# A change to a kernel

A Trainium2 kernel in raw Bass. Each change is traced through the code before it is run; then its result is given, and at the end why.

## The kernel

This version passes the check below. Parts that the changes do not touch are left out, as marked.

~~~python
from contextlib import ExitStack
import concourse.bass as bass
from concourse import mybir
def adaln_ssm_moe_kernel(nc, x_in, win_in, bin_in, bp_in, cp_in, dp_in, wout_in, bout_in, wr_in, br_in,
                         w1_in, b1_in, g1_in, be1_in, w2_in, b2_in, g2_in, be2_in, c_in, wmod_in, out):
    F32, F32R, BF16 = mybir.dt.float32, mybir.dt.float32r, mybir.dt.bfloat16
    I32, U32 = mybir.dt.int32, mybir.dt.uint32
    ALU = mybir.AluOpType
    ACT = mybir.ActivationFunctionType
    AX = mybir.AxisListType.X
    B, L, D = x_in.shape
    P = 128
    J = L // P
    T = B * L
    NT = T // P
    DI, NS = bp_in.shape
    CI = DI // P
    E, _, F = w1_in.shape
    CF = F // P
    TOPK = 2
    EPS = 1e-5
    DECAY = 0.9
    REGION = T + P
    EXPERT_TILES = TOPK * NT + E
    SPARE = E * REGION
    NSPARE = EXPERT_TILES - TOPK * NT
    ROW = D + 2
    NOWHERE = 65536.0
# ... lines 29 to 31 left out
    rows_d = nc.dram_tensor("expert_rows", (SPARE + NSPARE * P, ROW), F32, kind="Internal").ap()
    results_d = nc.dram_tensor("expert_results", (TOPK * T, D), F32, kind="Internal").ap()
    results_v = results_d.rearrange("(n p k) d -> p n (k d)", p=P, k=TOPK)
    gates_d = nc.dram_tensor("gate_b_rows", (1, B * D), F32, kind="Internal").ap()
    with ExitStack() as ctx:
        def sb(name, shape, dt=F32):
            return ctx.enter_context(nc.sbuf_tensor(name, shape, dt))
        def sem(name):
            return ctx.enter_context(nc.semaphore(name))
        bank = [ctx.enter_context(nc.psum_tensor(f"bank{n}", [P, 512], F32)) for n in range(8)]
        X = sb("X", [P, NT, D])
        W1 = sb("W1", [P, E, F])
        W2 = sb("W2", [P, E * CF, D])
        c2 = sb("c2", [P, E, D])
        g2 = sb("g2", [P, E, D])
        be2 = sb("be2", [P, E, D])
        gb_rows = sb("gb_rows", [P, B, D])
        win = sb("win", [P, DI])
# ... lines 50 to 54 left out
        wmod = sb("wmod", [P, 6 * D])
# ... lines 56 to 86 left out
        before = sb("before", [P, P], BF16)
# ... lines 88 to 103 left out
        st = [sb(f"st_{q}", [P, 2 * J, 6]) for q in range(2)]
        mv = [sb(f"mv_{q}", [P, 2 * J, 2]) for q in range(2)]
# ... lines 106 to 128 left out
        ones_e = sb("ones_e", [P, E])
        jump = sb("jump", [P, E])
        it_i = sb("it_i", [P, EXPERT_TILES], I32)
        it_f = sb("it_f", [P, EXPERT_TILES])
        past = sb("past", [P, E, EXPERT_TILES])
        hop = sb("hop", [P, E, EXPERT_TILES])
        tile_e = sb("tile_e", [P, EXPERT_TILES])
        tile_hop = sb("tile_hop", [P, EXPERT_TILES])
        tile_ei = sb("tile_ei", [P, EXPERT_TILES], I32)
        tile_row = sb("tile_row", [P, EXPERT_TILES], I32)
        hrow = [sb(f"hrow_{q}", [P, ROW]) for q in range(2)]
        h3T = [sb(f"h3T_{q}", [P, P]) for q in range(2)]
        r = h1T
        rT = h2T
        stf = [sb(f"stf_{q}", [P, 6]) for q in range(2)]
        mve = [sb(f"mve_{q}", [P, 2, 2]) for q in range(2)]
        sde = [sb(f"sde_{q}", [P, 2]) for q in range(2)]
        rse = [sb(f"rse_{q}", [P, 2]) for q in range(2)]
        v0 = [sb(f"v0_{q}", [P, D]) for q in range(2)]
        v = [sb(f"v_{q}", [P, D]) for q in range(2)]
        sty = [sb(f"sty_{q}", [P, 6]) for q in range(2)]
        vg = [sb(f"vg_{q}", [P, D]) for q in range(2)]
        y = [sb(f"y_{q}", [P, D]) for q in range(2)]
        targets = sb("targets", [P, EXPERT_TILES], I32)
        target = [sb(f"target_{q}", [P, 1], I32) for q in range(2)]
        gate = sb("gate", [P, TOPK, NT])
        SLOTS = 4
        y01 = [W1[:, :, :].rearrange("p e f -> p (e f)")[:, n * J * TOPK * D:(n + 1) * J * TOPK * D].rearrange(
            "p (j k) -> p j k", j=J) for n in range(SLOTS)]
        y0g = n1
        ysum = n2
        ygb = [t[:, :].rearrange("p (j d) -> p j d", j=J) for t in scan]
        XL = B // 2
        x_loaded = [sem(f"x_loaded{n}") for n in range(XL)]
        small_loaded = sem("small_loaded")
        mod_loaded = sem("mod_loaded")
        w1_loaded, w2_loaded, gains_loaded, rows_loaded = (
            sem("w1_loaded"), sem("w2_loaded"), sem("gains_loaded"), sem("rows_loaded"))
        b2_loaded = sem("b2_loaded")
        spare_stored = sem("spare_stored")
        pool_consts = sem("pool_consts")
        dve_setup, act_setup, pe_setup = sem("dve_setup"), sem("act_setup"), sem("pe_setup")
        gb_stored, gb_loaded, b1_stored = sem("gb_stored"), sem("gb_loaded"), sem("b1_stored")
        (n1_ready, t1_done, h1T_ready, xi0_done, xi1_done, xi0_ready, xi1_ready, z_done, u_done, skip_ready,
         scan_ready, mix_ready, mix_done) = [sem(n) for n in (
             "n1_ready", "t1_done", "h1T_ready", "xi0_done", "xi1_done", "xi0_ready", "xi1_ready", "z_done",
             "u_done", "skip_ready", "scan_ready", "mix_ready", "mix_done")]
        (x1_ready, n2_ready, t2_done, h2T_ready, back_done, logit_done, rows_ready, logit_ready, best_ready,
         besti_ready, hot_ready, hots_ready, carry_ready, rank_done, place_ready, placed_ready, slot_ready,
         hotsum_ready, ids_ready) = [sem(n) for n in (
             "x1_ready", "n2_ready", "t2_done", "h2T_ready", "back_done", "logit_done", "rows_ready", "logit_ready",
             "best_ready", "besti_ready", "hot_ready", "hots_ready", "carry_ready", "rank_done", "place_ready",
             "placed_ready", "slot_ready", "hotsum_ready", "ids_ready")]
        stats_ready, mv_ready, ve_ready, guess_ready, nm_ready = [sem(n) for n in (
            "stats_ready", "mv_ready", "ve_ready", "guess_ready", "nm_ready")]
        newton = [[sem(f"{what}{n}_ready") for what in ("sq", "hv", "rs")] for n in range(3)]
        spread_ready = sem("spread_ready")
        bias_done, means_done, c2_ready, w2_ready = sem("bias_done"), sem("means_done"), sem("c2_ready"), sem("w2_ready")
        rows_stored = [sem(f"rows_stored{q}") for q in range(2)]
        count_done, table_step, table_ready, padding_stored = (
            sem("count_done"), sem("table_step"), sem("table_ready"), sem("padding_stored"))
        hrow_loaded = [sem(f"hrow_loaded{q}") for q in range(2)]
        (t3_done, h3T_ready, h_done, r_ready, tr_done, rT_ready, y_done, stf_ready, v0_ready, v_ready, sty_ready,
         vg_ready, y_ready, targets_ready, target_ready) = [sem(n) for n in (
             "t3_done", "h3T_ready", "h_done", "r_ready", "tr_done", "rT_ready", "y_done", "stf_ready", "v0_ready",
             "v_ready", "sty_ready", "vg_ready", "y_ready", "targets_ready", "target_ready")]
        mve_ready, sde_ready, rse_ready = sem("mve_ready"), sem("sde_ready"), sem("rse_ready")
        results_stored = [sem(f"results_stored{q}") for q in range(2)]
        gate_ready = sem("gate_ready")
        y01_loaded = [sem(f"y01_loaded{n}") for n in range(SLOTS)]
        y0g_ready, ysum_ready, ygb_ready, o_ready = (
            sem("y0g_ready"), sem("ysum_ready"), sem("ygb_ready"), sem("o_ready"))
        out_stored = sem("out_stored")
        block = ctx.enter_context(nc.Block())
        HALF = EXPERT_TILES // 2
        PER = 16 * J * TOPK
        def on(i, n):
            return not isinstance(i, int) or 0 <= i < n
# ... lines 207 to 209 left out
        def norms(s):
            return slice(0 if on(s - 1, EXPERT_TILES) else 1, 2 if on(s - 4, EXPERT_TILES) else 1)
        def run(engine, step, first, loop, last):
            for s in range(first, loop[0]):
                step(s, s % 2, s // 2)
            with engine.Fori(loop[0] // 2, loop[1] // 2) as pair:
                step(pair * 2, 0, pair)
                step(pair * 2 + 1, 1, pair)
            for s in range(loop[1], last + 1):
                step(s, s % 2, s // 2)
        def run_tiles(name, engine, step, oldest):
            def one(s):
                return lambda k: engine.value_load(tile_ei[0:1, bass.ds(s + k, 1)], min_val=0, max_val=E - 1)
# ... lines 223 to 232 left out
        def tiles(b):
            return bass.ds(b * J, J)
        @block.sync
        def _(sp):
            sp.dma_start(c_sb[:], c_in).then_inc(mod_loaded, 16)
            sp.dma_start(wmod[:], wmod_in).then_inc(mod_loaded, 16)
            NX = NT // XL
            sp.dma_start(X[:, 0:NX, :], x_v[:, 0:NX, :]).then_inc(x_loaded[0], 16)
# ... lines 241 to 243 left out
            sp.dma_start(cp[:], cp_in).then_inc(small_loaded, 16)
            sp.dma_start(bcol[:], bin_in.rearrange("(c p) -> p c", p=P), allow_slow_non_contiguous=True).then_inc(small_loaded, 16)
            sp.dma_start(dcol[:], dp_in.rearrange("(c p) -> p c", p=P), allow_slow_non_contiguous=True).then_inc(small_loaded, 16)
            sp.dma_start(boutc[:], bout_in.rearrange("(p o) -> p o", o=1), allow_slow_non_contiguous=True).then_inc(small_loaded, 16)
            sp.dma_start(wr[:], wr_in).then_inc(small_loaded, 16)
            sp.dma_start(br[:], br_in.rearrange("(o e) -> o e", o=1).broadcast_to([P, E])).then_inc(small_loaded, 16)
            sp.dma_start(g1r[:], g1_in.rearrange("e (c p) -> (e c) p", p=P)).then_inc(gains_loaded, 16)
            sp.dma_start(be1r[:], be1_in.rearrange("e (c p) -> (e c) p", p=P)).then_inc(gains_loaded, 16)
            sp.dma_start(b1f[:], b1_in).then_inc(gains_loaded, 16)
            sp.dma_start(X[:, NX:2 * NX, :], x_v[:, NX:2 * NX, :]).then_inc(x_loaded[1], 16)
            def on_every_partition(src):
                return src.rearrange("(o e) d -> o e d", o=1).broadcast_to([P, E, D])
            sp.dma_start(c2[:], on_every_partition(b2_in)).then_inc(b2_loaded, 16)
            sp.dma_start(W2[:], w2_in.rearrange("e (c p) d -> p (e c) d", p=P)).then_inc(w2_loaded, 16)
            for n in range(2, XL):
                sp.dma_start(X[:, n * NX:(n + 1) * NX, :], x_v[:, n * NX:(n + 1) * NX, :]).then_inc(x_loaded[n], 16)
            sp.dma_start(g2[:], on_every_partition(g2_in)).then_inc(rows_loaded, 16)
            sp.dma_start(be2[:], on_every_partition(be2_in)).then_inc(rows_loaded, 16)
            sp.dma_start(W1[:], w1_in.rearrange("e p f -> p e f")).then_inc(w1_loaded, 16)
            sp.wait_ge(dve_setup, SETUP_GB)
            sp.dma_start(gates_d.rearrange("o (b d) -> (o b) d", b=B), gb_raw[:]).then_inc(gb_stored, 16)
            sp.wait_ge(gb_stored, 16)
            sp.dma_start(gb_rows[:], gates_d.rearrange("o (b d) -> o b d", b=B).broadcast_to([P, B, D])).then_inc(gb_loaded, 16)
            sp.wait_ge(dve_setup, SETUP_END)
            sp.wait_ge(act_setup, 2)
# ... lines 269 to 280 left out
            for q in range(2):
                sp.wait_ge(rows_stored[q], 16 * J * TOPK * (B // 2))
            def load_rows(i, q, first):
                start = sp.value_load(tile_row[0:1, bass.ds(i, 1)], min_val=0, max_val=SPARE + (NSPARE - 1) * P)
                if not first:
                    sp.wait_ge(t3_done, i - 1)
                    sp.wait_ge(targets_ready, i - 1)
                sp.dma_start(hrow[q][:], rows_d[bass.ds(start, P), :]).then_inc(hrow_loaded[q], 16)
# ... lines 289 to 295 left out
            def load_results(b, n):
                sp.dma_start(y01[n], results_v[:, tiles(b), :]).then_inc(y01_loaded[n], 16)
            def store_out(b):
                sp.wait_ge(o_ready, b + 1)
                sp.dma_start(out_v[:, tiles(b), :], X[:, tiles(b), :]).then_inc(out_stored, 16)
# ... lines 301 to 310 left out
            sp.wait_ge(out_stored, 16 * B)
        @block.gpsimd
        def _(pool):
            nc.gpsimd.iota(offs[:], pattern=[[1, P]], base=0, channel_multiplier=-1).then_inc(pool_consts, 1)
            nc.gpsimd.iota(iota_ei[:], pattern=[[1, E]], base=0, channel_multiplier=0).then_inc(pool_consts, 1)
            nc.gpsimd.iota(token_i[:], pattern=[[TOPK * P, NT]], base=0, channel_multiplier=TOPK).then_inc(pool_consts, 1)
            nc.gpsimd.iota(it_i[:], pattern=[[1, EXPERT_TILES]], base=0, channel_multiplier=0).then_inc(pool_consts, 1)
            nc.gpsimd.memset(decay[:], DECAY).then_inc(pool_consts, 1)
            nc.gpsimd.memset(ones[:], 1.0).then_inc(pool_consts, 1)
            pool.wait_ge(pool_consts, 6)
            def store_rows(b, q):
                pool.wait_ge(rows_ready, b + 1)
                pool.wait_ge(ids_ready, b + 1)
                pool.wait_ge(slot_ready, b + 1)
                pool.nop(nofuse=True)
                for j in range(J):
                    for k in range(TOPK):
                        nc.gpsimd.indirect_dma_start(
                            out=rows_d, out_offset=bass.IndirectOffsetOnAxis(ap=slot[q][:, j, k:k + 1], axis=0),
                            in_=rows[q][:, j, :], in_offset=None).then_inc(rows_stored[q], 16)
            with pool.Fori(0, B - 1, 2) as b:
                for q in range(2):
                    store_rows(b + q, q)
            def store_results(i, q, first):
                pool.wait_ge(targets_ready, i + 1)
                if not first:
                    pool.wait_ge(results_stored[q], (i - q) * 8)
                nc.gpsimd.tensor_copy(target[q][:], targets[:, bass.ds(i, 1)]).then_inc(target_ready, 1)
                pool.wait_ge(target_ready, i + 1)
                pool.wait_ge(y_ready, i + 1)
                pool.nop(nofuse=True)
                nc.gpsimd.indirect_dma_start(
                    out=results_d, out_offset=bass.IndirectOffsetOnAxis(ap=target[q][:], axis=0),
                    in_=y[q][:], in_offset=None, bounds_check=TOPK * T - 1, oob_is_err=False,
                ).then_inc(results_stored[q], 16)
# ... lines 346 to 350 left out
            with pool.Fori(0, B // 2) as pair:
                for q in range(2):
                    b = pair * 2 + q
                    pool.wait_ge(ygb_ready, b + 1)
                    nc.gpsimd.tensor_tensor(X[:, tiles(b), :], ygb[q][:], X[:, tiles(b), :], ALU.add).then_inc(o_ready, 1)
        @block.scalar
        def _(act):
            act.wait_ge(mod_loaded, 32)
            nc.scalar.activation(c_act[:], c_sb[:], ACT.Silu).then_inc(act_setup, 1)
            act.wait_ge(gains_loaded, 48)
            act.wait_ge(dve_setup, SETUP_PADDING)
            nc.scalar.activation(b1hi[:], b1f[:], ACT.Copy).then_inc(act_setup, 1)
            nc.scalar.activation(onesr[:], onesf[:], ACT.Copy).then_inc(act_setup, 1)
            act.wait_ge(dve_setup, SETUP_END)
            def normalise(b, dst, x_tiles, rs_, nm_, ready):
                for j in range(J):
                    ins = nc.scalar.activation(dst[:, j:j + 1, :], X[:, bass.ds(b * J + j, 1), :], ACT.Identity,
                                               bias=nm_[:, x_tiles + j:x_tiles + j + 1],
                                               scale=rs_[:, x_tiles + j:x_tiles + j + 1])
                ins.then_inc(ready, 1)
            def mixer_step(s, q, e):
                if on(s - 2, B):
                    act.wait_ge(nm_ready, s + 2)
                    normalise(s - 2, n2[q], 0, rs[1 - q], nm[1 - q], n2_ready)
                if on(s, B):
# ... lines 376 to 383 left out
                if on(s + 1, B):
                    act.wait_ge(nm_ready, s + 2)
                    normalise(s + 1, n1[1 - q], J, rs[1 - q], nm[1 - q], n1_ready)
                if on(s, B):
# ... lines 388 to 390 left out
                if on(s + 1, B):
# ... lines 392 to 398 left out
                    nc.scalar.activation(spread[1 - q][:], column.rearrange("p (c o) -> p c o", o=1).broadcast_to([P, CF, P]),
                                         ACT.Copy).then_inc(spread_ready, 1)
                if on(s - 2, B):
                    act.wait_ge(back_done, s - 1)
                    if on(s - 4, B):
                        act.wait_ge(rows_stored[q], (s - 2 - q) * (PER // 2))
                    nc.scalar.activation(rows[q][:, :, 0:D], bank[6][:].rearrange("p (j d) -> p j d", j=J),
                                         ACT.Copy).then_inc(rows_ready, 1)
            run(act, mixer_step, FIRST1, LOOP1, LAST1)
            def expert_step(s, q, _):
                if on(s + 1, EXPERT_TILES):
                    act.wait_ge(t3_done, s + 2)
                    nc.scalar.activation(h3T[1 - q][:], bank[0][:, 0:P], ACT.Copy).then_inc(h3T_ready, 1)
                if on(s, EXPERT_TILES):
                    act.wait_ge(h_done, s + 1)
                    nc.scalar.activation(r[q][:], bank[1 + q][:], ACT.Relu).then_inc(r_ready, 1)
                if on(s - 3, EXPERT_TILES):
                    act.wait_ge(v0_ready, s - 2)
                    if on(s - 5, EXPERT_TILES):
                        act.wait_ge(vg_ready, s - 4)
                    nc.scalar.activation(v[1 - q][:], v0[1 - q][:], ACT.Relu).then_inc(v_ready, 1)
                if on(s - 1, EXPERT_TILES):
                    act.wait_ge(tr_done, s)
                    nc.scalar.activation(rT[1 - q][:], bank[3][:], ACT.Copy).then_inc(rT_ready, 1)
                if on(s - 1, EXPERT_TILES) or on(s - 4, EXPERT_TILES):
                    n = norms(s)
                    act.wait_ge(mve_ready, s)
                    nc.scalar.activation(sde[q][:, n], mve[q][:, n, 1], ACT.Sqrt, bias=eps[:]).then_inc(sde_ready, 1)
# ... lines 427 to 430 left out
            def gate_first(b, n, loaded, first):
                q = n % 2
                act.wait_ge(y01_loaded[n], loaded)
                if not first:
                    act.wait_ge(ysum_ready, b - 1)
                for j in range(J):
                    ins = nc.scalar.activation(y0g[q][:, j, :], y01[n][:, j, 0:D], ACT.Copy,
                                               scale=gate[:, 0, bass.ds(b * J + j, 1)])
                ins.then_inc(y0g_ready, 1)
# ... lines 440 to 445 left out
        def _(dve):
            vec = nc.vector
            done = [0]
            def mark(ins):
                ins.then_inc(dve_setup, 1)
                done[0] += 1
# ... lines 452 to 506 left out
            def mixer_step(s, q, e):
                p = 1 - q
                both = slice(0 if on(s - 1, B) else J, 2 * J if on(s + 2, B) else J)
                a, b, c = s - 1, s + 2, s - 3
                any_norm = on(a, B) or on(b, B)
                if on(a, B):
                    dve.wait_ge(z_done, s)
                    vec.tensor_tensor_scan(scan[p][:], decay[:], bank[3][:], 0.0, ALU.mult, ALU.add).then_inc(scan_ready, 1)
                if on(b, B):
                    if isinstance(b, int):
                        for n in range(XL):
                            if b * J * XL // NT == n or (b == LOOP1[0] + 1 and n > 0):
                                dve.wait_ge(x_loaded[n], 16)
                    for j in range(J):
                        ins = vec.bn_stats(st[q][:, J + j, :], X[:, bass.ds(b * J + j, 1), :])
                    if not on(a, B):
                        ins.then_inc(stats_ready, 1)
                if on(c, B):
                    dve.wait_ge(logit_done, c + 1)
                    vec.tensor_tensor(logit[p][:], bank[7][:, 0:J * E].rearrange("p (j e) -> p j e", j=J),
                                      br[:].rearrange("p (o e) -> p o e", o=1).broadcast_to([P, J, E]),
                                      ALU.add).then_inc(logit_ready, 1)
                if on(a, B):
# ... lines 530 to 533 left out
                if on(c, B):
                    dve.wait_ge(logit_ready, c + 1)
                    dve.nop(nofuse=True)
                    for j in range(J):
                        ins = vec.max(best[p][:, j, :], logit[p][:, j, :])
                    ins.then_inc(best_ready, 1)
                if on(c, B):
                    dve.wait_ge(best_ready, c + 1)
                    dve.nop(nofuse=True)
                    for j in range(J):
                        ins = vec.max_index(besti[p][:, j, :], best[p][:, j, :], logit[p][:, j, :])
                    ins.then_inc(besti_ready, 1)
                if on(c, B):
                    dve.wait_ge(besti_ready, c + 1)
                    vec.tensor_tensor(
                        hot[p][:], iota_e[:].rearrange("p (a b e) -> p a b e", a=1, b=1).broadcast_to([P, J, TOPK, E]),
                        besti[p][:, :, 0:TOPK].rearrange("p j (k o) -> p j k o", o=1).broadcast_to([P, J, TOPK, E]),
                        ALU.is_equal).then_inc(hot_ready, 1)
                    vec.tensor_tensor(lead[:, tiles(c)], best[p][:, :, 0], best[p][:, :, 1], ALU.subtract)
# ... lines 553 to 562 left out
                if on(a, B):
                    dve.wait_ge(x1_ready, s)
                    dve.nop(nofuse=True)
                    for j in range(J):
                        ins = vec.bn_stats(st[q][:, j, :], X[:, bass.ds(a * J + j, 1), :])
                    ins.then_inc(stats_ready, 1)
                def square(n):
                    if any_norm:
                        dve.wait_ge(newton[n - 1][2] if n else guess_ready, s + 3)
                        vec.tensor_tensor(sq[q][:, both], rs[q][:, both], rs[q][:, both], ALU.mult).then_inc(newton[n][0], 1)
                def times_v(n):
                    if any_norm:
                        dve.wait_ge(newton[n][0], s + 3)
                        vec.scalar_tensor_tensor(hv[q][:, both], sq[q][:, both], -0.5, ve[q][:, both], ALU.mult,
                                                 ALU.mult).then_inc(newton[n][1], 1)
                def refine(n):
                    if any_norm:
                        dve.wait_ge(newton[n][1], s + 3)
                        vec.scalar_tensor_tensor(rs[q][:, both], hv[q][:, both], 1.5, rs[q][:, both], ALU.add,
                                                 ALU.mult).then_inc(newton[n][2], 1)
                def weights(ch):
# ... lines 584 to 589 left out
                    if on(s, B) and q == 1:
                        if ch == 0:
                            dve.wait_ge(means_done, e + 1)
                        w = W2[:, bass.ds(e * CF + ch, 1), :]
                        ins = vec.scalar_tensor_tensor(
                            w, w, g1T[:, bass.ds(e * CF + ch, 1)], bank[0][:, 0:D].rearrange("p (o d) -> p o d", o=1),
                            ALU.mult, ALU.subtract)
                        if ch == CF - 1:
                            ins.then_inc(w2_ready, 1)
                if any_norm:
                    dve.wait_ge(stats_ready, s + 3)
                    dve.nop(nofuse=True)
                    for j in range(both.start, both.stop):
                        ins = vec.bn_aggr(mv[q][:, j, :], st[q][:, j, :])
                    ins.then_inc(mv_ready, 1)
                if on(c, B):
                    dve.wait_ge(hots_ready, c + 1)
                    vec.tensor_reduce(hotsum[p][:], hots[p][:].rearrange("p j e -> p e j"), axis=AX,
                                      op=ALU.add).then_inc(hotsum_ready, 1)
                if any_norm:
                    dve.wait_ge(mv_ready, s + 3)
                    vec.tensor_scalar(ve[q][:, both], mv[q][:, both, 1], EPS, None, ALU.add).then_inc(ve_ready, 1)
                weights(0)
                if any_norm:
                    dve.wait_ge(ve_ready, s + 3)
                    vec.tensor_scalar(rs[q][:, both].bitcast(I32), ve[q][:, both].bitcast(I32), -0.5, float(0x5F3759DF),
                                      ALU.mult, ALU.add).then_inc(guess_ready, 1)
                weights(1)
                square(0)
# ... lines 619 to 645 left out
                if any_norm:
                    dve.wait_ge(newton[2][2], s + 3)
                    vec.scalar_tensor_tensor(nm[q][:, both], mv[q][:, both, 0], -1.0, rs[q][:, both], ALU.mult,
                                             ALU.mult).then_inc(nm_ready, 1)
            run(dve, mixer_step, FIRST1, LOOP1, LAST1)
            ticks = [0]
            def link(ins):
                ins.then_inc(table_step, 1)
                ticks[0] += 1
                dve.wait_ge(table_step, ticks[0])
            dve.wait_ge(count_done, 1)
            vec.tensor_copy(cnt_i[:], bank[7][:, 0:E])
            link(vec.tensor_scalar(cnt[:], bank[7][:, 0:E], float(P - 1), None, ALU.add))
            link(vec.tensor_copy(nt_i[:], cnt[:]))
            link(vec.tensor_scalar(nt_i[:], nt_i[:], P.bit_length() - 1, None, ALU.logical_shift_right))
            link(vec.tensor_copy(nt_f[:], nt_i[:]))
            vec.tensor_scalar(jump[:], nt_f[:], -float(P), float(REGION), ALU.mult, ALU.add)
            link(vec.tensor_tensor_scan(ends[:], ones_e[:], nt_f[:], 0.0, ALU.mult, ALU.add))
            for e in range(E):
                vec.tensor_scalar(past[:, e, :], it_f[:], ends[:, e:e + 1], None, ALU.is_ge)
                ins = vec.tensor_scalar(hop[:, e, :], it_f[:], ends[:, e:e + 1], jump[:, e:e + 1], ALU.is_ge, ALU.mult)
            link(ins)
            vec.tensor_reduce(tile_e[:], past[:].rearrange("p e i -> p i e"), axis=AX, op=ALU.add)
            link(vec.tensor_reduce(tile_hop[:], hop[:].rearrange("p e i -> p i e"), axis=AX, op=ALU.add))
            vec.tensor_scalar(tile_ei[:], tile_e[:], float(E - 1), None, ALU.min)
            vec.scalar_tensor_tensor(tile_row[:], it_f[:], float(P), tile_hop[:], ALU.mult, ALU.add).then_inc(table_ready, 1)
            dve.wait_ge(table_ready, 1)
            dve.wait_ge(rows_loaded, 32)
            def wide(ap):
                return ap.rearrange("p (o d) -> p o d", o=1)
            def target_of(i, q):
                dve.wait_ge(hrow_loaded[q], (i + 2 - q) * 8)
                vec.scalar_tensor_tensor(targets[:, bass.ds(i, 1)], hrow[q][:, D + 1:D + 2], tile_e[:, bass.ds(i, 1)],
                                         hrow[q][:, D:D + 1], ALU.not_equal, ALU.add).then_inc(targets_ready, 1)
            def expert_step(s, q, expert):
                p = 1 - q
                if on(s - 2, EXPERT_TILES) or on(s - 5, EXPERT_TILES):
                    n = norms(s - 1)
                    dve.wait_ge(sde_ready, s - 1)
                    vec.reciprocal(rse[p][:, n], sde[p][:, n]).then_inc(rse_ready, 1)
                if on(s - 5, EXPERT_TILES):
                    e = expert(-5)
                    vec.scalar_tensor_tensor(wide(vg[p][:]), wide(v[p][:]), mve[p][:, 1, 0:1], g2[:, bass.ds(e, 1), :],
                                             ALU.subtract, ALU.mult).then_inc(vg_ready, 1)
                if on(s - 3, EXPERT_TILES):
                    e3 = expert(-3)
                    dve.wait_ge(y_done, s - 2)
                    dve.wait_ge(rse_ready, s - 2)
                    vec.scalar_tensor_tensor(wide(v0[p][:]), wide(bank[4 + p][:, 0:D]), rse[q][:, 0:1],
                                             c2[:, bass.ds(e3, 1), :], ALU.mult, ALU.add).then_inc(v0_ready, 1)
                if on(s - 1, EXPERT_TILES):
                    dve.wait_ge(r_ready, s)
                    dve.nop(nofuse=True)
                    vec.bn_stats(stf[p][:], r[p][:]).then_inc(stf_ready, 1)
                if on(s - 4, EXPERT_TILES):
                    dve.wait_ge(v_ready, s - 3)
                    dve.nop(nofuse=True)
                    vec.bn_stats(sty[q][:], v[q][:]).then_inc(sty_ready, 1)
                if on(s - 5, EXPERT_TILES):
                    dve.wait_ge(vg_ready, s - 4)
                    dve.wait_ge(rse_ready, s - 1)
                    if on(s - 7, EXPERT_TILES):
                        dve.wait_ge(results_stored[p], (s - 5 - p) * 8)
                    vec.scalar_tensor_tensor(wide(y[p][:]), wide(vg[p][:]), rse[p][:, 1:2], be2[:, bass.ds(e, 1), :],
                                             ALU.mult, ALU.add).then_inc(y_ready, 1)
                if on(s + 1, EXPERT_TILES):
                    target_of(s + 1, p)
                if on(s - 1, EXPERT_TILES):
                    dve.wait_ge(stf_ready, s)
                    dve.nop(nofuse=True)
                    ins = vec.bn_aggr(mve[q][:, 0, :], stf[p][:])
                if on(s - 4, EXPERT_TILES):
                    dve.wait_ge(sty_ready, s - 3)
                    dve.nop(nofuse=True)
                    ins = vec.bn_aggr(mve[q][:, 1, :], sty[q][:])
                if on(s - 1, EXPERT_TILES) or on(s - 4, EXPERT_TILES):
                    ins.then_inc(mve_ready, 1)
# ... lines 723 to 725 left out
            def sums(b, n, first):
                q = n % 2
                dve.wait_ge(y0g_ready, b + 1)
                for j in range(J):
                    ins = vec.scalar_tensor_tensor(ysum[q][:, j, :], y01[n][:, j, D:2 * D], gate[:, 1, bass.ds(b * J + j, 1)],
                                                   y0g[q][:, j, :], ALU.mult, ALU.add)
                ins.then_inc(ysum_ready, 1)
                dve.wait_ge(ysum_ready, b + 1)
                if not first:
                    dve.wait_ge(o_ready, b - 1)
                vec.tensor_tensor(ygb[q][:], ysum[q][:], gb_rows[:, bass.ds(b, 1), :].broadcast_to([P, J, D]),
                                  ALU.mult).then_inc(ygb_ready, 1)
# ... lines 738 to 743 left out
        def _(pe):
# ... lines 745 to 749 left out
            for n in range(5):
                mm(bank[1][:, n * B:(n + 1) * B], wmod[:, n * D:(n + 1) * D], cT[:], start=True, stop=True)
            mm(bank[2][0:B, 0:D], cT[:], wmod[:, 5 * D:6 * D], start=True, stop=True).then_inc(pe_setup, 1)
            pe.wait_ge(small_loaded, 16 * 9)
            for ch in range(CI):
                ins = tr(bank[3][:, ch * NS:(ch + 1) * NS], cp[:, ch * P:(ch + 1) * P], ident[0:NS, 0:NS])
            ins.then_inc(pe_setup, 1)
            pe.wait_ge(gains_loaded, 48)
            tr(bank[4][:, 0:E * CF], g1r[:], ident[0:E * CF, 0:E * CF])
            tr(bank[4][:, E * CF:2 * E * CF], be1r[:], ident[0:E * CF, 0:E * CF]).then_inc(pe_setup, 1)
            pe.wait_ge(dve_setup, SETUP_END)
            def transpose_batch(to, of):
                for j in range(J):
                    ins = tr(bank[to][:, j * P:(j + 1) * P], of(j), ident[:])
                return ins
            def mixer_step(s, q, e):
                p = 1 - q
                if on(s, B):
                    pe.wait_ge(h1T_ready, s + 1)
                    mm(bank[1][:], win[:, 0:P], h1T[q][:], start=True, stop=True).then_inc(xi0_done, 1)
                    mm(bank[2][:], win[:, P:2 * P], h1T[q][:], start=True, stop=True).then_inc(xi1_done, 1)
                    if isinstance(s, int) and s == 0:
                        pe.wait_ge(w2_loaded, 16)
                    pe.wait_ge(spread_ready, s + 1)
                    for ch in range(CF):
# ... lines 775 to 786 left out
                if on(s - 3, B):
# ... lines 788 to 795 left out
                    mm(acc, ones[:], carry[:].rearrange("p (o e) -> p o e", o=1).broadcast_to([P, J, E]),
                       start=False, stop=True).then_inc(rank_done, 1)
                if on(s, B):
                    pe.wait_ge(xi0_ready, s + 1)
                    mm(bank[3][:], wz[:, 0, :], xi[q][:, 0, :], start=True, stop=False)
                    pe.wait_ge(xi1_ready, s + 1)
                    mm(bank[3][:], wz[:, 1, :], xi[q][:, 1, :], start=False, stop=True).then_inc(z_done, 1)
                    mm(bank[4][:], wu[:, 0, :], xi[q][:, 0, :], start=True, stop=False)
                    mm(bank[4][:], wu[:, 1, :], xi[q][:, 1, :], start=False, stop=True).then_inc(u_done, 1)
                if on(s + 1, B):
                    pe.wait_ge(n1_ready, s + 2)
# ... lines 807 to 809 left out
                if on(s - 2, B):
# ... lines 811 to 813 left out
                    for j in range(J):
                        ins = mm(bank[7][:, j * E:(j + 1) * E], h2T[q][:, j * P:(j + 1) * P], wr[:], start=True, stop=True)
                    ins.then_inc(logit_done, 1)
                    transpose_batch(6, lambda j: h2T[q][:, j * P:(j + 1) * P]).then_inc(back_done, 1)
            run(pe, mixer_step, FIRST1, LOOP1, LAST1)
            pe.wait_ge(carry_ready, B)
            pe.wait_ge(place_ready, B)
            mm(bank[7][:, 0:E], ones[:], carry[:], start=True, stop=True).then_inc(count_done, 1)
            pe.wait_ge(w1_loaded, 16)
            pe.wait_ge(b1_stored, 32)
            pe.wait_ge(table_ready, 1)
            def expert_step(s, q, expert):
                p = 1 - q
                if on(s + 1, EXPERT_TILES):
                    pe.wait_ge(hrow_loaded[p], (s + 3 - p) * 8)
                    if on(s, EXPERT_TILES):
                        pe.wait_ge(h3T_ready, s + 1)
                    tr(bank[0][:, 0:P], hrow[p][:, 0:D], ident[:]).then_inc(t3_done, 1)
                if on(s, EXPERT_TILES):
                    e = expert(0)
                    h = bank[1 + q][:].rearrange("p (o f) -> p o f", o=1)
                    pe.wait_ge(h3T_ready, s + 1)
                    if on(s - 2, EXPERT_TILES):
                        pe.wait_ge(r_ready, s - 1)
                    mm(h, onesr[:], b1_parts[:, bass.ds(e, 1), :], start=True, stop=False)
                    mm(h, h3T[q][:], W1[:, bass.ds(e, 1), :], start=False, stop=True).then_inc(h_done, 1)
                if on(s - 1, EXPERT_TILES):
                    pe.wait_ge(r_ready, s)
                    if on(s - 2, EXPERT_TILES):
                        pe.wait_ge(rT_ready, s - 1)
                    for ch in range(CF):
                        ins = tr(bank[3][:, ch * P:(ch + 1) * P], r[p][:, ch * P:(ch + 1) * P], ident[:])
                    ins.then_inc(tr_done, 1)
                if on(s - 2, EXPERT_TILES):
                    e2 = expert(-2)
                    acc = bank[4 + q][:, 0:D].rearrange("p (o d) -> p o d", o=1)
                    pe.wait_ge(rT_ready, s - 1)
                    if on(s - 4, EXPERT_TILES):
                        pe.wait_ge(v0_ready, s - 3)
                    for ch in range(CF):
                        ins = mm(acc, rT[q][:, ch * P:(ch + 1) * P], W2[:, bass.ds(e2 * CF + ch, 1), :],
                                 start=(ch == 0), stop=(ch == CF - 1))
                    ins.then_inc(y_done, 1)
            run_tiles(mybir.EngineType.PE, pe, expert_step, -2)
SETUP_PADDING, SETUP_CT, SETUP_GB, SETUP_END = 2, 3, 7, 12
_INS = ['L0_attn_x', 'L0_attn_Win', 'L0_attn_bin_', 'L0_attn_Bp', 'L0_attn_Cp', 'L0_attn_Dp', 'L0_attn_Wout',
        'L0_attn_bout', 'L0_ffn_Wr', 'L0_ffn_br', 'L0_ffn_W1', 'L0_ffn_b1', 'L0_ffn_g1', 'L0_ffn_be1', 'L0_ffn_W2',
        'L0_ffn_b2', 'L0_ffn_g2', 'L0_ffn_be2', 'L0_c', 'L0_wmod']
def kernel(**inputs):
# ... lines 863 to 867 left out
    for name in _INS:
        a = _np.ascontiguousarray(inputs[name])
        arrays[f"in_{name}"] = a
        args.append(nc.dram_tensor(f"in_{name}", a.shape, mybir.dt.from_np(a.dtype), kind="ExternalInput").ap())
    shape = tuple(inputs['L0_attn_x'].shape)
    args.append(nc.dram_tensor("out_x", shape, mybir.dt.float32, kind="ExternalOutput").ap())
# ... lines 874 to 877 left out
~~~

## The check

Each version is built for the chip and then run in the instruction-level simulator with its race detector on. The run must end, and the outputs must be finite and agree with the reference within bounds. A version can fail by a data race, a semaphore race, a deadlock, NaN or inf, wrong values, a read of memory that it has not written, or a refusal by the build. The simulator fills memory that was never written with NaN and refuses most reads of bytes that still belong to an earlier tile. The race detector takes semaphore waits and drains, with what follows from them, as order. Queue order serves between TensorE's matmuls and transposes, except in the row-tile case below; on another engine it does not order a compute instruction's write after an earlier compute instruction's read, whatever the distance. It also counts as data races, when nothing orders them, two engines on one PSUM bank and 32-partition quadrant, reads included; two matmuls from different row tiles of one tiling mode into one bank and quadrant; and two Pool instructions in which different Q7 cores both read or both write the same 16 partitions, the cores being counted from each operand's start partition. A wait on an engine's compute instruction covers its earlier compute instructions. Most reads of SBUF or PSUM bytes last written under another tensor's name are refused, padding included.

## Change 1, to the kernel above

~~~diff
--- before.py
+++ after.py
@@ -40,7 +40,8 @@
             return ctx.enter_context(nc.semaphore(name))
         bank = [ctx.enter_context(nc.psum_tensor(f"bank{n}", [P, 512], F32)) for n in range(8)]
         X = sb("X", [P, NT, D])
-        W1 = sb("W1", [P, E, F])
+        W1hi = sb("W1hi", [P, E, F], F32R)
+        W1lo = sb("W1lo", [P, E, F], F32R)
         W2 = sb("W2", [P, E * CF, D])
         c2 = sb("c2", [P, E, D])
         g2 = sb("g2", [P, E, D])
@@ -132,19 +133,23 @@
         it_f = sb("it_f", [P, EXPERT_TILES])
         past = sb("past", [P, E, EXPERT_TILES])
         hop = sb("hop", [P, E, EXPERT_TILES])
+        W1E = 2
+        w1_raw = [t[:].rearrange("p e i -> p (e i)")[:, 0:W1E * F].rearrange("p (e f) -> p e f", e=W1E)
+                  for t in (past, hop)]
         tile_e = sb("tile_e", [P, EXPERT_TILES])
         tile_hop = sb("tile_hop", [P, EXPERT_TILES])
         tile_ei = sb("tile_ei", [P, EXPERT_TILES], I32)
         tile_row = sb("tile_row", [P, EXPERT_TILES], I32)
         hrow = [sb(f"hrow_{q}", [P, ROW]) for q in range(2)]
-        h3T = [sb(f"h3T_{q}", [P, P]) for q in range(2)]
+        h3hi = [sb(f"h3hi_{q}", [P, P], F32R) for q in range(2)]
+        h3lo = [sb(f"h3lo_{q}", [P, P], F32R) for q in range(2)]
         r = h1T
         rT = h2T
         stf = [sb(f"stf_{q}", [P, 6]) for q in range(2)]
         mve = [sb(f"mve_{q}", [P, 2, 2]) for q in range(2)]
         sde = [sb(f"sde_{q}", [P, 2]) for q in range(2)]
         rse = [sb(f"rse_{q}", [P, 2]) for q in range(2)]
-        v0 = [sb(f"v0_{q}", [P, D]) for q in range(2)]
+        v0 = [wmod[:, n * D:(n + 1) * D] for n in range(2)]
         v = [sb(f"v_{q}", [P, D]) for q in range(2)]
         sty = [sb(f"sty_{q}", [P, 6]) for q in range(2)]
         vg = [sb(f"vg_{q}", [P, D]) for q in range(2)]
@@ -153,7 +158,7 @@
         target = [sb(f"target_{q}", [P, 1], I32) for q in range(2)]
         gate = sb("gate", [P, TOPK, NT])
         SLOTS = 4
-        y01 = [W1[:, :, :].rearrange("p e f -> p (e f)")[:, n * J * TOPK * D:(n + 1) * J * TOPK * D].rearrange(
+        y01 = [W2[:, :, :].rearrange("p e d -> p (e d)")[:, n * J * TOPK * D:(n + 1) * J * TOPK * D].rearrange(
             "p (j k) -> p j k", j=J) for n in range(SLOTS)]
         y0g = n1
         ysum = n2
@@ -162,9 +167,11 @@
         x_loaded = [sem(f"x_loaded{n}") for n in range(XL)]
         small_loaded = sem("small_loaded")
         mod_loaded = sem("mod_loaded")
-        w1_loaded, w2_loaded, gains_loaded, rows_loaded = (
-            sem("w1_loaded"), sem("w2_loaded"), sem("gains_loaded"), sem("rows_loaded"))
+        w1_loaded = [sem(f"w1_loaded{q}") for q in range(2)]
+        w2_loaded, gains_loaded, rows_loaded = (
+            sem("w2_loaded"), sem("gains_loaded"), sem("rows_loaded"))
         b2_loaded = sem("b2_loaded")
+        w1hi_ready, w1lo_ready = sem("w1hi_ready"), sem("w1lo_ready")
         spare_stored = sem("spare_stored")
         pool_consts = sem("pool_consts")
         dve_setup, act_setup, pe_setup = sem("dve_setup"), sem("act_setup"), sem("pe_setup")
@@ -179,18 +186,18 @@
              "x1_ready", "n2_ready", "t2_done", "h2T_ready", "back_done", "logit_done", "rows_ready", "logit_ready",
              "best_ready", "besti_ready", "hot_ready", "hots_ready", "carry_ready", "rank_done", "place_ready",
              "placed_ready", "slot_ready", "hotsum_ready", "ids_ready")]
-        stats_ready, mv_ready, ve_ready, guess_ready, nm_ready = [sem(n) for n in (
-            "stats_ready", "mv_ready", "ve_ready", "guess_ready", "nm_ready")]
+        mv_ready, ve_ready, guess_ready, nm_ready = [sem(n) for n in ("mv_ready", "ve_ready", "guess_ready", "nm_ready")]
         newton = [[sem(f"{what}{n}_ready") for what in ("sq", "hv", "rs")] for n in range(3)]
+        stats_ready, first_stats_ready = sem("stats_ready"), sem("first_stats_ready")
         spread_ready = sem("spread_ready")
         bias_done, means_done, c2_ready, w2_ready = sem("bias_done"), sem("means_done"), sem("c2_ready"), sem("w2_ready")
         rows_stored = [sem(f"rows_stored{q}") for q in range(2)]
         count_done, table_step, table_ready, padding_stored = (
             sem("count_done"), sem("table_step"), sem("table_ready"), sem("padding_stored"))
         hrow_loaded = [sem(f"hrow_loaded{q}") for q in range(2)]
-        (t3_done, h3T_ready, h_done, r_ready, tr_done, rT_ready, y_done, stf_ready, v0_ready, v_ready, sty_ready,
+        (t3_done, h3hi_ready, h3lo_ready, h_done, r_ready, tr_done, rT_ready, y_done, stf_ready, v0_ready, v_ready, sty_ready,
          vg_ready, y_ready, targets_ready, target_ready) = [sem(n) for n in (
-             "t3_done", "h3T_ready", "h_done", "r_ready", "tr_done", "rT_ready", "y_done", "stf_ready", "v0_ready",
+             "t3_done", "h3hi_ready", "h3lo_ready", "h_done", "r_ready", "tr_done", "rT_ready", "y_done", "stf_ready", "v0_ready",
              "v_ready", "sty_ready", "vg_ready", "y_ready", "targets_ready", "target_ready")]
         mve_ready, sde_ready, rse_ready = sem("mve_ready"), sem("sde_ready"), sem("rse_ready")
         results_stored = [sem(f"results_stored{q}") for q in range(2)]
@@ -259,7 +266,10 @@
                 sp.dma_start(X[:, n * NX:(n + 1) * NX, :], x_v[:, n * NX:(n + 1) * NX, :]).then_inc(x_loaded[n], 16)
             sp.dma_start(g2[:], on_every_partition(g2_in)).then_inc(rows_loaded, 16)
             sp.dma_start(be2[:], on_every_partition(be2_in)).then_inc(rows_loaded, 16)
-            sp.dma_start(W1[:], w1_in.rearrange("e p f -> p e f")).then_inc(w1_loaded, 16)
+            for n in range(E // W1E):
+                if n >= 2:
+                    sp.wait_ge(w1lo_ready, n - 1)
+                sp.dma_start(w1_raw[n % 2], w1_in[n * W1E:(n + 1) * W1E].rearrange("e p f -> p e f")).then_inc(w1_loaded[n % 2], 16)
             sp.wait_ge(dve_setup, SETUP_GB)
             sp.dma_start(gates_d.rearrange("o (b d) -> (o b) d", b=B), gb_raw[:]).then_inc(gb_stored, 16)
             sp.wait_ge(gb_stored, 16)
@@ -318,6 +328,12 @@
             nc.gpsimd.memset(decay[:], DECAY).then_inc(pool_consts, 1)
             nc.gpsimd.memset(ones[:], 1.0).then_inc(pool_consts, 1)
             pool.wait_ge(pool_consts, 6)
+            for n in range(E // W1E):
+                part = slice(n * W1E, (n + 1) * W1E)
+                pool.wait_ge(w1_loaded[n % 2], n // 2 * 16 + 16)
+                nc.gpsimd.tensor_copy(W1hi[:, part, :], w1_raw[n % 2]).then_inc(w1hi_ready, 1)
+                pool.wait_ge(w1hi_ready, n + 1)
+                nc.gpsimd.tensor_tensor(W1lo[:, part, :], w1_raw[n % 2], W1hi[:, part, :], ALU.subtract).then_inc(w1lo_ready, 1)
             def store_rows(b, q):
                 pool.wait_ge(rows_ready, b + 1)
                 pool.wait_ge(ids_ready, b + 1)
@@ -408,7 +424,7 @@
             def expert_step(s, q, _):
                 if on(s + 1, EXPERT_TILES):
                     act.wait_ge(t3_done, s + 2)
-                    nc.scalar.activation(h3T[1 - q][:], bank[0][:, 0:P], ACT.Copy).then_inc(h3T_ready, 1)
+                    nc.scalar.activation(h3hi[1 - q][:], bank[0][:, 0:P], ACT.Copy).then_inc(h3hi_ready, 1)
                 if on(s, EXPERT_TILES):
                     act.wait_ge(h_done, s + 1)
                     nc.scalar.activation(r[q][:], bank[1 + q][:], ACT.Relu).then_inc(r_ready, 1)
@@ -416,7 +432,7 @@
                     act.wait_ge(v0_ready, s - 2)
                     if on(s - 5, EXPERT_TILES):
                         act.wait_ge(vg_ready, s - 4)
-                    nc.scalar.activation(v[1 - q][:], v0[1 - q][:], ACT.Relu).then_inc(v_ready, 1)
+                    nc.scalar.activation(v[1 - q][:], v0[1 - q], ACT.Relu).then_inc(v_ready, 1)
                 if on(s - 1, EXPERT_TILES):
                     act.wait_ge(tr_done, s)
                     nc.scalar.activation(rT[1 - q][:], bank[3][:], ACT.Copy).then_inc(rT_ready, 1)
@@ -519,8 +535,7 @@
                                 dve.wait_ge(x_loaded[n], 16)
                     for j in range(J):
                         ins = vec.bn_stats(st[q][:, J + j, :], X[:, bass.ds(b * J + j, 1), :])
-                    if not on(a, B):
-                        ins.then_inc(stats_ready, 1)
+                    ins.then_inc(first_stats_ready, 1)
                 if on(c, B):
                     dve.wait_ge(logit_done, c + 1)
                     vec.tensor_tensor(logit[p][:], bank[7][:, 0:J * E].rearrange("p (j e) -> p j e", j=J),
@@ -537,6 +552,13 @@
                     for j in range(J):
                         ins = vec.max(best[p][:, j, :], logit[p][:, j, :])
                     ins.then_inc(best_ready, 1)
+                if on(b, B):
+                    dve.wait_ge(first_stats_ready, b + 1)
+                    dve.nop(nofuse=True)
+                    for j in range(J, 2 * J):
+                        ins = vec.bn_aggr(mv[q][:, j, :], st[q][:, j, :])
+                    if not on(a, B):
+                        ins.then_inc(mv_ready, 1)
                 if on(c, B):
                     dve.wait_ge(best_ready, c + 1)
                     dve.nop(nofuse=True)
@@ -596,10 +618,10 @@
                             ALU.mult, ALU.subtract)
                         if ch == CF - 1:
                             ins.then_inc(w2_ready, 1)
-                if any_norm:
-                    dve.wait_ge(stats_ready, s + 3)
+                if on(a, B):
+                    dve.wait_ge(stats_ready, s)
                     dve.nop(nofuse=True)
-                    for j in range(both.start, both.stop):
+                    for j in range(J):
                         ins = vec.bn_aggr(mv[q][:, j, :], st[q][:, j, :])
                     ins.then_inc(mv_ready, 1)
                 if on(c, B):
@@ -661,6 +683,7 @@
             link(vec.tensor_copy(nt_f[:], nt_i[:]))
             vec.tensor_scalar(jump[:], nt_f[:], -float(P), float(REGION), ALU.mult, ALU.add)
             link(vec.tensor_tensor_scan(ends[:], ones_e[:], nt_f[:], 0.0, ALU.mult, ALU.add))
+            dve.wait_ge(w1lo_ready, E // W1E)
             for e in range(E):
                 vec.tensor_scalar(past[:, e, :], it_f[:], ends[:, e:e + 1], None, ALU.is_ge)
                 ins = vec.tensor_scalar(hop[:, e, :], it_f[:], ends[:, e:e + 1], jump[:, e:e + 1], ALU.is_ge, ALU.mult)
@@ -691,7 +714,7 @@
                     e3 = expert(-3)
                     dve.wait_ge(y_done, s - 2)
                     dve.wait_ge(rse_ready, s - 2)
-                    vec.scalar_tensor_tensor(wide(v0[p][:]), wide(bank[4 + p][:, 0:D]), rse[q][:, 0:1],
+                    vec.scalar_tensor_tensor(wide(v0[p]), wide(bank[4 + p][:, 0:D]), rse[q][:, 0:1],
                                              c2[:, bass.ds(e3, 1), :], ALU.mult, ALU.add).then_inc(v0_ready, 1)
                 if on(s - 1, EXPERT_TILES):
                     dve.wait_ge(r_ready, s)
@@ -710,6 +733,9 @@
                                              ALU.mult, ALU.add).then_inc(y_ready, 1)
                 if on(s + 1, EXPERT_TILES):
                     target_of(s + 1, p)
+                if on(s + 1, EXPERT_TILES):
+                    dve.wait_ge(h3hi_ready, s + 2)
+                    vec.tensor_tensor(h3lo[p][:], bank[0][:, 0:P], h3hi[p][:], ALU.subtract).then_inc(h3lo_ready, 1)
                 if on(s - 1, EXPERT_TILES):
                     dve.wait_ge(stf_ready, s)
                     dve.nop(nofuse=True)
@@ -819,7 +845,7 @@
             pe.wait_ge(carry_ready, B)
             pe.wait_ge(place_ready, B)
             mm(bank[7][:, 0:E], ones[:], carry[:], start=True, stop=True).then_inc(count_done, 1)
-            pe.wait_ge(w1_loaded, 16)
+            pe.wait_ge(w1lo_ready, E // W1E)
             pe.wait_ge(b1_stored, 32)
             pe.wait_ge(table_ready, 1)
             def expert_step(s, q, expert):
@@ -827,16 +853,18 @@
                 if on(s + 1, EXPERT_TILES):
                     pe.wait_ge(hrow_loaded[p], (s + 3 - p) * 8)
                     if on(s, EXPERT_TILES):
-                        pe.wait_ge(h3T_ready, s + 1)
+                        pe.wait_ge(h3lo_ready, s + 1)
                     tr(bank[0][:, 0:P], hrow[p][:, 0:D], ident[:]).then_inc(t3_done, 1)
                 if on(s, EXPERT_TILES):
                     e = expert(0)
                     h = bank[1 + q][:].rearrange("p (o f) -> p o f", o=1)
-                    pe.wait_ge(h3T_ready, s + 1)
+                    pe.wait_ge(h3lo_ready, s + 1)
                     if on(s - 2, EXPERT_TILES):
                         pe.wait_ge(r_ready, s - 1)
                     mm(h, onesr[:], b1_parts[:, bass.ds(e, 1), :], start=True, stop=False)
-                    mm(h, h3T[q][:], W1[:, bass.ds(e, 1), :], start=False, stop=True).then_inc(h_done, 1)
+                    mm(h, h3hi[q][:], W1hi[:, bass.ds(e, 1), :], start=False, stop=False)
+                    mm(h, h3hi[q][:], W1lo[:, bass.ds(e, 1), :], start=False, stop=False)
+                    mm(h, h3lo[q][:], W1hi[:, bass.ds(e, 1), :], start=False, stop=True).then_inc(h_done, 1)
                 if on(s - 1, EXPERT_TILES):
                     pe.wait_ge(r_ready, s)
                     if on(s - 2, EXPERT_TILES):
~~~

### Trace

1. Hunks in order.
- `W1` becomes `W1hi`, `W1lo` (F32R, [P, E, F] each).
- `w1_raw[0]`, `w1_raw[1]` are views of `past`, `hop`, `W1E * F` columns.
- `h3T` becomes `h3hi`, `h3lo` (F32R).
- `v0` becomes columns 0:2D of `wmod`.
- `y01` moves from `W1` to `W2`.
- Semaphores: `w1_loaded[2]`, `w1hi_ready`, `w1lo_ready`, `first_stats_ready`, `h3hi_ready`, `h3lo_ready`.
- SP: W1 loaded in `E // W1E` chunks, with a wait on `w1lo_ready`.
- Pool: copy to `W1hi`, subtract to `W1lo`.
- ACT: writes `h3hi`; reads `v0[1 - q]`.
- DVE mixer: the statistics of batch b get their own semaphore and an earlier `bn_aggr`; the old `bn_aggr` covers batch a only.
- DVE: `w1lo_ready` wait before `past`/`hop`; `v0[p]` write; `h3lo` from `bank[0]`.
- PE: waits on `w1lo_ready`, `h3lo_ready`; three matmuls replace one.

2. Sizes. `weights` treats expert e at q == 1 of step s, so E = B/2. `bank[6]` split by J with D columns gives J·D = 512; `tr(bank[0][:, 0:P], hrow[p][:, 0:D])` gives D = 128, J = 4; `bank[1 + q][:]` against `W1[:, e, :]` gives F = 512, CF = 4. B is not printed. For B = 16: E = 8, NT = 64, EXPERT_TILES = 136, `past` holds 1088 columns, and the view needs 1024. `y01` needs 4·4·2·128 = 4096 columns; `W2` has E·CF·D = E·F, the size of the old `W1`, so the view fits as before. Growth is E·F·4 = 16 KiB, plus 1 KiB for `h3lo`, less 1 KiB for `v0`. The total cannot be formed; allocations are left out.

3. Staging of W1. Chunk 0 lands in `past`, chunk 1 in `hop`, each on its own semaphore. Chunk 2 waits `w1lo_ready >= 1`, the subtract of chunk 0, Pool's last read of `past`; chunk 3 waits for 2. Pool waits 16, 16, 32, 32 on `w1_loaded[0]`, `[1]`, `[0]`, `[1]`; one DMA is in flight per semaphore. The subtract follows `pool.wait_ge(w1hi_ready, n + 1)`. All operands start at partition 0. DVE overwrites the staging only after `dve.wait_ge(w1lo_ready, E // W1E)`. Can SP's new wait hang? Pool needs only SP's earlier DMAs, so the chain advances. The views keep the names `past` and `hop`.

4. F32R operands. The DMA is F32 to F32, no cast on the SP queue. `W1hi`, `W1lo`, `h3hi`, `h3lo` are each written by an engine with an F32R output before PE reads them. Whether Pool may write or read float32r, the Trainium skill does not say; a refusal stays possible. hi·hi + hi·lo + lo·hi drops only lo·lo. The group keeps one `start=True`.

5. `bank[0]` in the expert phase. PE transposes tile i, `t3_done` = i+1; ACT reads after that wait, `h3hi_ready` = i+1; DVE at s = i−1 waits `h3hi_ready >= s + 2` = i+1, so its read follows ACT's; PE's transpose of tile i+1 at s = i waits `h3lo_ready >= s + 1`. No two engines meet in the bank. Overwrite of `h3hi[p]` for tile i+2: in PE's step i+1 the transpose is tile i+2, issued after the matmuls of tile i in step i, and a wait on it covers them. DVE's read of `h3hi` for tile i is covered through `h3lo_ready`. `h3lo[p]` follows by the same chain.

6. `v0` in `wmod`. PE's setup matmuls read `wmod`; DVE's first write waits `y_done`, a later PE instruction, which covers them. Reuse of `v0[p]` for tile s−3 against ACT's read for tile s−5: at step s−1 DVE waited `v_ready >= s - 4`, which is that read.

7. `y01` in `W2`. The last reader of `W2` is the `y_done` group of the last tile. The waits before `load_results` (lines 289 to 295) are left out. Results stores follow `y_ready`, which follows `y_done`; a wait on all `results_stored` would cover it.

8. Mixer counts. `first_stats_ready` is raised once per b, so b+1 is met exactly. `stats_ready` now counts batch a only: at s = 1, a = 0, value 1; at s = B, value B; the wait is s. `mv_ready`: s = −2, −1, 0 increment from the new block (1, 2, 3), s = 1 to B from the old (4 up to B+3); the wait `s + 3` matches. The later `bn_aggr` covers the earlier one on the same engine.

9. Moved write of `mv[q][:, J:2J]`. Who read these bytes last? Step s−2, same q: `ve` reads column 1 and is waited through `ve_ready`; `nm[q] = mv[q][:, both, 0] * ...` reads column 0 and raises `nm_ready` to s+1. DVE queue order does not order a write after an earlier read, so a wait must cover that `nm` instruction. Any DVE wait on a DVE instruction of step s−1 does: `dve.wait_ge(mv_ready, s + 3)` in step s−1 waits on a `bn_aggr` issued after `nm` of step s−2. At s = 0: step −1 waits `mv_ready >= 2`, raised by its own `bn_aggr`, issued after `nm` of step −2. Also `first_stats_ready >= b + 1` in step s is raised by a later DVE instruction. The write is ordered.

10. Write of `st[q][:, J + j]` at step s against the `bn_aggr` read at s−2: `mv_ready` in step s−2 covers it. `st[q][:, j]` and `mv[q][:, 0:J]` keep their places; the `stats_ready` wait orders both. In the last steps, `both` = 0:J, and `mv` 0:J is written by the old block. In the first three steps `both` = J:2J, written by the new one. No unwritten read arises.

11. Neighbours of the `h3lo` instruction. It has one PSUM input and one SBUF input, fp32 read from PSUM, output in SBUF. A cycle? DVE step s waits `h3hi_ready` s+2, from ACT step s, which needs `t3_done` s+2 from PE step s, which needs `h3lo_ready` s+1 from DVE step s−1 and `hrow_loaded` for tile s+1, which DVE's `target_of(s + 1, p)` already needed. ACT reaches step s after `mve_ready >= s - 1` from DVE step s−1 and `v0_ready` s−3 likewise. PE reaches step s after `v0_ready >= s - 4`. All point backwards. The first step s = −1 must exist for DVE; `target_of(s + 1, p)` has the same guard and handles tile 0 there. `run_tiles` is partly left out.

12. Weighing. No printed line yields a race, a miscount or a cycle. Open points, by when they would be met: a build refusal over the added 16 KiB of SBUF or over float32r on Pool, neither shown by printed lines; the fit of `w1_raw` in `past`, 1024 of 1088 under the inferred B; then the unprinted waits before `load_results`. The riskiest new access is DVE's read of `bank[0]` between ACT's read and PE's next transpose, closed by `dve.wait_ge(h3hi_ready, s + 2)` and `pe.wait_ge(h3lo_ready, s + 1)`. The version is expected to pass, with a refusal as the main risk.

Verdict before the run: it passes the check (chance of passing: 62 in 100).

### Result

The version passed the check.

## Why change 1 passed

A near version failed with a data race:

~~~text
RaceCondition: Single-core race (core 0)
WRITE(hop) without proper synchronization with prior op READ(hop) which is Pool instruction #19, but this WRITE is only synchronized with Pool instructions through #18.
Prior Instruction I-462 :  PL TensorTensor wait:S[w1hi_ready]>=4 out=[dt.float32r@W1lo_set+3072:[[4096, 128], [1, 1024]]] in=[dt.float32@hop_set:[[1088, 128], [1, 1024]], dt.float32r@W1hi_set+3072:[[4096, 128], [1, 1024]]] op=AluOpType.subtract  update:S[w1lo_ready]++1
[cut]
~~~

From that version to this one:

~~~diff
--- before.py
+++ after.py
@@ -684,4 +684,5 @@
             vec.tensor_scalar(jump[:], nt_f[:], -float(P), float(REGION), ALU.mult, ALU.add)
             link(vec.tensor_tensor_scan(ends[:], ones_e[:], nt_f[:], 0.0, ALU.mult, ALU.add))
+            dve.wait_ge(w1lo_ready, E // W1E)
             for e in range(E):
                 vec.tensor_scalar(past[:, e, :], it_f[:], ends[:, e:e + 1], None, ALU.is_ge)
~~~

To make room for `W1hi` and `W1lo`, the raw weights are staged in `w1_raw`, views of `past` and `hop`, which DVE later overwrites with the tile table. With E // W1E = 4 chunks, chunk 3 lies in `hop`, and its last reader is Pool's subtract `W1lo[:, part, :] = w1_raw[n % 2] - W1hi[:, part, :]`. The message names it: I-462 waits `w1hi_ready>=4`, writes `W1lo` at offset 3072 (3 · 1024), reads 1024 of the 1088 columns of `hop`, and raises `w1lo_ready`.

Without the added line, the write of `hop` was ordered only through Pool #18, one short of #19. The message is cut before that write; the only printed write of `hop` after the loads is DVE's `vec.tensor_scalar(hop[:, e, :], ...)`, in the loop that the added wait precedes. SP's `sp.wait_ge(w1lo_ready, n - 1)` stops at 2, the subtract of chunk 1. Three Pool instructions lie between that subtract and #19, so this wait covers neither #18 nor #19; the message does not show the chain that reaches #18. PE's wait for 4 stands after `count_done`, so DVE gains nothing from it.

`dve.wait_ge(w1lo_ready, E // W1E)` waits for the fourth increment, I-462 itself. The rule comes from the check and the message: a write after another engine's read needs a wait that covers it. The Trainium skill, "Trainium Architecture — The Big Picture", calls unsynchronised access to the same memory a real hazard. The change ran in the simulator only; the chip: not run.

The trace in hindsight. The forecast was right. Step 3 decided it: "DVE overwrites the staging only after `dve.wait_ge(w1lo_ready, E // W1E)`", the line the near version lacked. Step 12 named the `bank[0]` read as riskiest; the only failure a run shows lay at `hop`.

Step 2 guessed B = 16; the message confirms its sizes: rows of 1088 in `hop`, 4096 in `W1lo`, 1024 read. Step 7 rested on the left-out waits before `load_results`, step 11 on `run_tiles`. The pass settles, for build and simulator, the 16 KiB growth, float32r on Pool and the `y01` move into `W2`.

To carry over. When a change stages data in a buffer that another engine writes later, find the last reader of the last chunk and check that the later writer's own chain of waits reaches that reader's full count. Waits that recycle the staging slots stop before the final chunks and do not cover them.
